# Start-up rework of the recommendation ranker: bias-row loads moved to the sync queue behind the first-layer weights, and the cross-layer constants computed inside the first step

A Trainium2 kernel in raw Bass, reviewed for correctness before it was run.

## The reference

~~~python
import numpy as np
import jax
import jax.numpy as jnp
def _softmax(x, axis=-1):
    return jax.nn.softmax(x, axis=axis)
def _gelu(x):
    return jax.nn.gelu(x, approximate=True)
def _silu(x):
    return jax.nn.silu(x)
def _sigmoid(x):
    return jax.nn.sigmoid(x)
def _layernorm(x, axis=-1, eps=1e-05):
    m = jnp.mean(x, axis=axis, keepdims=True)
    v = jnp.var(x, axis=axis, keepdims=True)
    return (x - m) / jnp.sqrt(v + eps)
def _scatter_add(tgt, idx, src, axis=0):
    return tgt.at[idx].add(src)
def _segment_sum(src, seg, n):
    return jax.ops.segment_sum(src, seg, n)
kernel_name = 'mk_rec_standalone_d1_rec_r8_72999e'
def setup_inputs(seed: int=0):
    np.random.seed(seed)
    _w = jnp.asarray
    def _rec_inputs():
        import jax
        import jax.numpy as jnp
        _rk = jax.random.key(seed)
        r_ids = jnp.stack([jax.random.randint(jax.random.fold_in(jax.random.fold_in(_rk, 1), 0), (2048,), 449, 999945, jnp.int32), jax.random.randint(jax.random.fold_in(jax.random.fold_in(_rk, 1), 1), (2048,), 18, 999839, jnp.int32), jax.random.randint(jax.random.fold_in(jax.random.fold_in(_rk, 1), 2), (2048,), 611, 999903, jnp.int32), jax.random.randint(jax.random.fold_in(jax.random.fold_in(_rk, 1), 3), (2048,), 200, 999716, jnp.int32), jax.random.randint(jax.random.fold_in(jax.random.fold_in(_rk, 1), 4), (2048,), 1, 999701, jnp.int32), jax.random.randint(jax.random.fold_in(jax.random.fold_in(_rk, 1), 5), (2048,), 64, 999919, jnp.int32), jax.random.randint(jax.random.fold_in(jax.random.fold_in(_rk, 1), 6), (2048,), 28, 999409, jnp.int32), jax.random.randint(jax.random.fold_in(jax.random.fold_in(_rk, 1), 7), (2048,), 49, 999881, jnp.int32), jax.random.randint(jax.random.fold_in(jax.random.fold_in(_rk, 1), 8), (2048,), 81, 999921, jnp.int32), jax.random.randint(jax.random.fold_in(jax.random.fold_in(_rk, 1), 9), (2048,), 341, 999959, jnp.int32), jax.random.randint(jax.random.fold_in(jax.random.fold_in(_rk, 1), 10), (2048,), 145, 999885, jnp.int32), jax.random.randint(jax.random.fold_in(jax.random.fold_in(_rk, 1), 11), (2048,), 1564, 999830, jnp.int32), jax.random.randint(jax.random.fold_in(jax.random.fold_in(_rk, 1), 12), (2048,), 427, 999549, jnp.int32), jax.random.randint(jax.random.fold_in(jax.random.fold_in(_rk, 1), 13), (2048,), 331, 999050, jnp.int32), jax.random.randint(jax.random.fold_in(jax.random.fold_in(_rk, 1), 14), (2048,), 3, 999906, jnp.int32), jax.random.randint(jax.random.fold_in(jax.random.fold_in(_rk, 1), 15), (2048,), 62, 999689, jnp.int32), jax.random.randint(jax.random.fold_in(jax.random.fold_in(_rk, 1), 16), (2048,), 30, 999653, jnp.int32), jax.random.randint(jax.random.fold_in(jax.random.fold_in(_rk, 1), 17), (2048,), 574, 999883, jnp.int32), jax.random.randint(jax.random.fold_in(jax.random.fold_in(_rk, 1), 18), (2048,), 275, 999449, jnp.int32), jax.random.randint(jax.random.fold_in(jax.random.fold_in(_rk, 1), 19), (2048,), 6, 999437, jnp.int32), jax.random.randint(jax.random.fold_in(jax.random.fold_in(_rk, 1), 20), (2048,), 171, 999767, jnp.int32), jax.random.randint(jax.random.fold_in(jax.random.fold_in(_rk, 1), 21), (2048,), 782, 999991, jnp.int32), jax.random.randint(jax.random.fold_in(jax.random.fold_in(_rk, 1), 22), (2048,), 11, 999726, jnp.int32), jax.random.randint(jax.random.fold_in(jax.random.fold_in(_rk, 1), 23), (2048,), 276, 999500, jnp.int32), jax.random.randint(jax.random.fold_in(jax.random.fold_in(_rk, 1), 24), (2048,), 29, 999909, jnp.int32), jax.random.randint(jax.random.fold_in(jax.random.fold_in(_rk, 1), 25), (2048,), 42, 124982, jnp.int32)], axis=1)
        return r_ids
    r_ids = _rec_inputs()
    def _L0_rec_setup():
        import jax, jax.numpy as jnp
        import numpy as np
        B, F, E, H = (512, 26, 64, 125000)
        D = F * E
        key = jax.random.key(seed)
        ks = jax.random.split(key, 12)
        s = 0.02
        return {'ids': jax.random.randint(ks[0], (B, F), 0, H), 'emb': jax.random.normal(ks[1], (H, E), jnp.float32) * s, 'cross_w': jax.random.normal(ks[2], (3, D), jnp.float32) * s, 'cross_b': jnp.zeros((3, D), jnp.float32), 'w1': jax.random.normal(ks[3], (D, 1024), jnp.float32) * s, 'b1': jnp.zeros((1024,), jnp.float32), 'w2': jax.random.normal(ks[4], (1024, 512), jnp.float32) * s, 'b2': jnp.zeros((512,), jnp.float32), 'w3': jax.random.normal(ks[5], (512, 256), jnp.float32) * s, 'b3': jnp.zeros((256,), jnp.float32), 'out_w': jax.random.normal(ks[6], (D + 256, 1), jnp.float32) * s, 'out_b': jnp.zeros((), jnp.float32)}
    _L0_rec_all = _L0_rec_setup()
    _L0_rec_in = {k: v for k, v in _L0_rec_all.items() if k in ('emb', 'cross_w', 'cross_b', 'w1', 'b1', 'w2', 'b2', 'w3', 'b3', 'out_w', 'out_b')}
    del _L0_rec_all
    return {'r_ids': r_ids, 'L0_rec_emb': _L0_rec_in['emb'], 'L0_rec_cross_w': _L0_rec_in['cross_w'], 'L0_rec_cross_b': _L0_rec_in['cross_b'], 'L0_rec_w1': _L0_rec_in['w1'], 'L0_rec_b1': _L0_rec_in['b1'], 'L0_rec_w2': _L0_rec_in['w2'], 'L0_rec_b2': _L0_rec_in['b2'], 'L0_rec_w3': _L0_rec_in['w3'], 'L0_rec_b3': _L0_rec_in['b3'], 'L0_rec_out_w': _L0_rec_in['out_w'], 'L0_rec_out_b': _L0_rec_in['out_b']}
def reference(r_ids, L0_rec_emb, L0_rec_cross_w, L0_rec_cross_b, L0_rec_w1, L0_rec_b1, L0_rec_w2, L0_rec_b2, L0_rec_w3, L0_rec_b3, L0_rec_out_w, L0_rec_out_b):
    import jax
    import jax.numpy as jnp
    def _L0_rec_ref(ids, emb, cross_w, cross_b, w1, b1, w2, b2, w3, b3, out_w, out_b):
        import jax, jax.numpy as jnp
        import numpy as np
        B, F, E, H = (512, 26, 64, 125000)
        D = F * E
        x0 = emb[ids].reshape(ids.shape[0], -1)
        x = x0
        for i in range(cross_w.shape[0]):
            s = x @ cross_w[i]
            x = x0 * s[:, None] + cross_b[i] + x
        h = jax.nn.relu(x0 @ w1 + b1)
        h = jax.nn.relu(h @ w2 + b2)
        h = jax.nn.relu(h @ w3 + b3)
        logit = jnp.concatenate([x, h], axis=1) @ out_w + out_b
        return jax.nn.sigmoid(logit)
    y = _L0_rec_ref(r_ids, L0_rec_emb, L0_rec_cross_w, L0_rec_cross_b, L0_rec_w1, L0_rec_b1, L0_rec_w2, L0_rec_b2, L0_rec_w3, L0_rec_b3, L0_rec_out_w, L0_rec_out_b)
    return y
_drawn_inputs = setup_inputs
def setup_inputs(seed=0):
    import zlib
    import numpy as np
    out = dict(_drawn_inputs(seed))
    spreads = {'L0_rec_cross_b': (0.0, 0.8),
     'L0_rec_b1': (0.0, 0.8),
     'L0_rec_b2': (0.0, 0.8),
     'L0_rec_b3': (0.0, 0.494)}
    factors = {'L0_rec_emb': 8.0,
     'L0_rec_cross_w': 8.0,
     'L0_rec_w1': 8.0,
     'L0_rec_w2': 8.0,
     'L0_rec_w3': 8.0}
    for name, (base, spread) in spreads.items():
        noise = np.random.default_rng([zlib.crc32(name.encode()), seed]).standard_normal(out[name].shape)
        drawn = base * np.exp(spread * noise) if base else spread * noise
        out[name] = jnp.asarray(drawn.astype(out[name].dtype))
    for name, factor in factors.items():
        out[name] = (out[name] * factor).astype(out[name].dtype)
    return out
~~~

## The kernel before

This version passed the check below.

~~~python
import concourse.bass as bass
from concourse import mybir
from contextlib import ExitStack
def dcn_ranker_kernel(nc, r_ids, emb, cross_w, cross_b, w1, b1, w2, b2, w3, b3, out_w, out_b, out):
    F32 = mybir.dt.float32
    F32R = mybir.dt.float32r
    I32 = mybir.dt.int32
    ALU = mybir.AluOpType
    ACT = mybir.ActivationFunctionType
    P = 128
    B, F = r_ids.shape
    H, E = emb.shape
    D = F * E
    N1, N2, N3 = w1.shape[1], w2.shape[1], w3.shape[1]
    CROSS = cross_w.shape[0]
    TILES = B // P
    K1, K2, K3 = D // P, N1 // P, N2 // P
    VECS = CROSS + 1
    W1C = N1 + VECS
    FPK = P // E
    SIZES = [4, 4, 3, 2]
    NG = len(SIZES)
    GROUPS = [list(range(sum(SIZES[:g]), sum(SIZES[:g + 1]))) for g in range(NG)]
    assert sum(SIZES) == K1
    NF = [len(g) * FPK for g in GROUPS]
    F0 = [g[0] * FPK for g in GROUPS]
    cut = -(-W1C // 3)
    cut += cut % 2
    PIECES = [(0, cut), (cut, W1C - (W1C - cut) // 2), (W1C - (W1C - cut) // 2, W1C)]
    assert all((b - a) % 2 == 0 and 256 <= b - a <= 512 for a, b in PIECES)
    HB = N1 // P // 2
    assert N1 % P == 0 and N2 == 4 * P and N3 <= 512 and NG % 2 == 0 and HB * P <= 512
    STAGE = N1
    W2K, W3K = STAGE // N2, STAGE // N3
    LOADS = [("w1", k, 1) for k in range(K1)]
    LOADS += [("w2", k, W2K) for k in range(0, K2, W2K)]
    LOADS += [("w3", k, W3K) for k in range(0, K3, W3K)]
    SLOTS = 4
    W2_SPLIT = K1 + K2 // W2K
    SPLITS = [range(0, 7), range(7, 12), range(12, 16), range(16, len(LOADS))]
    assert all(GROUPS[g][-1] < SPLITS[g].stop for g in range(NG))
    ctx = ExitStack()
    with ctx:
        def sb(name, shape, dt=F32):
            return ctx.enter_context(nc.sbuf_tensor(name, shape, dt))
        def pb(name):
            return ctx.enter_context(nc.psum_tensor(name, [P, 512], F32))
        def sem(name):
            return ctx.enter_context(nc.semaphore(name))
        w1_hi, w1_lo = sb("w1_hi", [P, K1, W1C], F32R), sb("w1_lo", [P, K1, W1C], F32R)
        w2_hi, w2_lo = sb("w2_hi", [P, K2, N2], F32R), sb("w2_lo", [P, K2, N2], F32R)
        w3_hi, w3_lo = sb("w3_hi", [P, K3, N3], F32R), sb("w3_lo", [P, K3, N3], F32R)
        stage = sb("stage", [P, SLOTS, STAGE])
        h1, h2, h3 = stage[:, 2, :], stage[:, 3, 0:N2], stage[:, 3, N2:N2 + N3]
        b1_rows, b2_rows, b3_rows = sb("b1_rows", [P, N1]), sb("b2_rows", [P, N2]), sb("b3_rows", [P, N3])
        out_w_rows = sb("out_w_rows", [P, N3])
        out_b_rows = sb("out_b_rows", [P, 1])
        x_raw = sb("x_raw", [P, D])
        xT_hi, xT_lo = sb("xT_hi", [P, K1, P], F32R), sb("xT_lo", [P, K1, P], F32R)
        h1T_hi, h1T_lo = sb("h1T_hi", [P, K2, P], F32R), sb("h1T_lo", [P, K2, P], F32R)
        h2T_hi, h2T_lo = sb("h2T_hi", [P, K3, P], F32R), sb("h2T_lo", [P, K3, P], F32R)
        ids = sb("ids", [P, TILES * F], I32)
        idx = sb("idx", [P, TILES * F], I32)
        tile_idx = sb("tile_idx", [P, F], I32)
        assert D - 2 * TILES * F >= NF[0] * E
        clamped, wrap = x_raw[:, D - TILES * F:D], x_raw[:, D - 2 * TILES * F:D - TILES * F]
        VR = (2 * CROSS + 1) * K1
        vec_rows = sb("vec_rows", [VR, P])
        vec_cols = sb("vec_cols", [P, VR])
        identity = sb("identity", [P, P])
        ones = sb("ones", [P, P])
        bias_sums = sb("bias_sums", [P, CROSS, K1])
        products = sb("products", [P, K1])
        partials = sb("partials", [P, CROSS])
        consts = sb("consts", [P, CROSS])
        dots = sb("dots", [P, TILES, VECS])
        h3_dots = sb("h3_dots", [P, TILES])
        scale = sb("scale", [P, TILES])
        term = sb("term", [P, TILES])
        logits = sb("logits", [P, TILES])
        result = sb("result", [P, TILES])
        table = sb("table", [P, 1])
        l1_bank = [pb(f"l1_bank{i}") for i in range(3)]
        l23_bank = pb("l23_bank")
        x_bank = [pb(f"x_bank{i}") for i in range(2)]
        h_bank = [pb(f"h_bank{i}") for i in range(2)]
        ids_loaded = sem("ids_loaded")
        vecs_loaded = sem("vecs_loaded")
        rows_loaded = sem("rows_loaded")
        stage_loaded = [sem(f"stage_loaded{i}") for i in range(SLOTS)]
        hi_split = sem("hi_split")
        weights_split = sem("weights_split")
        identity_set = sem("identity_set")
        ones_set = sem("ones_set")
        vecs_transposed = sem("vecs_transposed")
        vec_cols_ready = sem("vec_cols_ready")
        cross_hi_ready = sem("cross_hi_ready")
        cross_ready = sem("cross_ready")
        partials_ready = sem("partials_ready")
        consts_summed = sem("consts_summed")
        gathered = [sem(f"gathered{g}") for g in range(NG)]
        gather_begun = sem("gather_begun")
        idx_ready = sem("idx_ready")
        x_transposed = sem("x_transposed")
        xT_hi_ready = sem("xT_hi_ready")
        xT_ready = sem("xT_ready")
        l1_done = sem("l1_done")
        h1_ready = sem("h1_ready")
        h1_transposed = sem("h1_transposed")
        h1T_hi_ready = sem("h1T_hi_ready")
        h1T_ready = sem("h1T_ready")
        l2_done = sem("l2_done")
        h2_ready = sem("h2_ready")
        h2_transposed = sem("h2_transposed")
        h2T_hi_ready = sem("h2T_hi_ready")
        h2T_ready = sem("h2T_ready")
        l3_done = sem("l3_done")
        h3_ready = sem("h3_ready")
        h3_read = sem("h3_read")
        chained = sem("chained")
        logits_ready = sem("logits_ready")
        result_ready = sem("result_ready")
        stored = sem("stored")
        block = ctx.enter_context(nc.Block())
        @block.sync
        def _(sync):
            sync.dma_start(ids[:, :], r_ids.rearrange("(p t) f -> p (t f)", p=P)).then_inc(ids_loaded, 16)
            for n, (name, k, m) in enumerate(LOADS):
                if n >= SLOTS:
                    sync.wait_ge(weights_split, n - SLOTS + 1)
                src = {"w1": w1, "w2": w2, "w3": w3}[name][k * P:(k + m) * P, :]
                dst = stage[:, n % SLOTS, :]
                if m > 1:
                    src = src.rearrange("(m p) c -> p m c", m=m)
                    dst = dst.rearrange("p (m c) -> p m c", m=m)
                sync.dma_start(dst, src).then_inc(stage_loaded[n % SLOTS], 16)
            sync.wait_ge(result_ready, 1)
            sync.dma_start(out[:, 0].rearrange("(p t) -> p t", p=P), result[:, :]).then_inc(stored, 16)
            sync.wait_ge(stored, 16)
        @block.gpsimd
        def _(pool):
            pool.memset(identity[:, :], 0.0).then_inc(identity_set, 1)
            pool.wait_ge(identity_set, 1)
            pool.affine_select(out=identity[:, :], in_=identity[:, :], compare_op=ALU.not_equal, fill=1.0,
                               base=0, pattern=[[-1, P]], channel_multiplier=1).then_inc(identity_set, 1)
            pool.memset(ones[:, :], 1.0).then_inc(ones_set, 1)
            with pool.Fori(0, TILES) as t:
                for g in range(NG):
                    pool.wait_ge(idx_ready, NG * t + g + 1)
                    pool.sem_inc(gather_begun, 1)
                    for f in range(F0[g], F0[g] + NF[g]):
                        pool.indirect_dma_start(
                            out=x_raw[:, f * E:(f + 1) * E], out_offset=None, in_=emb,
                            in_offset=bass.IndirectOffsetOnAxis(ap=tile_idx[:, f:f + 1], axis=0),
                        ).then_inc(gathered[g], 16)
        @block.scalar
        def _(act):
            act.dma_start(vec_rows[0:CROSS * K1, :], cross_w.rearrange("v (k p) -> (v k) p", p=P)).then_inc(vecs_loaded, 16)
            act.dma_start(vec_rows[CROSS * K1:VECS * K1, :],
                          out_w[0:D, 0].rearrange("(k p) -> k p", p=P)).then_inc(vecs_loaded, 16)
            act.dma_start(vec_rows[VECS * K1:VR, :], cross_b.rearrange("v (k p) -> (v k) p", p=P)).then_inc(vecs_loaded, 16)
            for rows, src in ((b1_rows, b1), (b2_rows, b2), (b3_rows, b3), (out_b_rows, out_b)):
                act.dma_start(rows[:, :], src.rearrange("(o n) -> o n", o=1).broadcast_to([P, src.shape[0]])).then_inc(rows_loaded, 16)
            act.dma_start(out_w_rows[:, :],
                          out_w[D:D + N3, 0].rearrange("(o n) -> o n", o=1).broadcast_to([P, N3])).then_inc(rows_loaded, 16)
            act.wait_ge(ones_set, 1)
            act.activation(table[:, :], ones[:, 0:1], ACT.Sigmoid)
            def split_hi(n):
                name, k, m = LOADS[n]
                act.wait_ge(stage_loaded[n % SLOTS], 16 * (n // SLOTS + 1))
                dst = {"w1": w1_hi, "w2": w2_hi, "w3": w3_hi}[name][:, k:k + m, 0:STAGE // m]
                src = stage[:, n % SLOTS, :].rearrange("p (m c) -> p m c", m=m)
                act.activation(dst, src, ACT.Copy).then_inc(hi_split, 1)
            def x_hi(t, g):
                act.wait_ge(x_transposed, NG * t + g + 1)
                ks, n = GROUPS[g], len(GROUPS[g])
                act.activation(xT_hi[:, ks[0]:ks[0] + n, :].rearrange("p k b -> p (k b)"),
                               x_bank[g % 2][:, 0:n * P], ACT.Copy).then_inc(xT_hi_ready, 1)
            def h1_hi(t):
                for half in range(2):
                    act.wait_ge(h1_transposed, 2 * t + half + 1)
                    act.activation(h1T_hi[:, half * HB:(half + 1) * HB, :].rearrange("p k b -> p (k b)"),
                                   h_bank[half][:, 0:HB * P], ACT.Relu).then_inc(h1T_hi_ready, 1)
            def h2_hi(t):
                act.wait_ge(h2_transposed, t + 1)
                act.activation(h2T_hi[:, :, :].rearrange("p k b -> p (k b)"), h_bank[0][:, 0:K3 * P],
                               ACT.Relu).then_inc(h2T_hi_ready, 1)
            def first_step():
                for g in range(NG):
                    for n in SPLITS[g]:
                        split_hi(n)
                    x_hi(0, g)
                h1_hi(0)
                x_hi(1, 0)
            def step(t, h2_of=None):
                x_hi(t, 1)
                if h2_of is not None:
                    h2_hi(h2_of)
                x_hi(t, 2)
                x_hi(t, 3)
                x_hi(t + 1, 0)
                h1_hi(t)
            def last_step(t):
                x_hi(t, 1)
                h2_hi(t - 2)
                x_hi(t, 2)
                x_hi(t, 3)
                h2_hi(t - 1)
                h1_hi(t)
                h2_hi(t)
            act.wait_ge(vecs_transposed, 1)
            act.activation(vec_cols[:, :], h_bank[0][:, 0:VR], ACT.Copy).then_inc(vec_cols_ready, 1)
            act.wait_ge(vec_cols_ready, 1)
            act.activation(w1_hi[:, :, N1:W1C], vec_cols[:, 0:VECS * K1].rearrange("p (v k) -> p k v", v=VECS),
                           ACT.Copy).then_inc(cross_hi_ready, 1)
            first_step()
            step(1)
            with act.Fori(2, TILES - 1) as t:
                step(t, h2_of=t - 2)
            last_step(TILES - 1)
            act.wait_ge(logits_ready, 1)
            act.activation(result[:, :], logits[:, :], ACT.Sigmoid).then_inc(result_ready, 1)
        @block.vector
        def _(dve):
            links = [0]
            def link(instruction):
                links[0] += 1
                instruction.then_inc(chained, 1)
                dve.wait_ge(chained, links[0])
            def split_lo(n):
                name, k, m = LOADS[n]
                dve.wait_ge(hi_split, n + 1)
                hi, lo = {"w1": (w1_hi, w1_lo), "w2": (w2_hi, w2_lo), "w3": (w3_hi, w3_lo)}[name]
                src = stage[:, n % SLOTS, :].rearrange("p (m c) -> p m c", m=m)
                dve.tensor_tensor(lo[:, k:k + m, 0:STAGE // m], src, hi[:, k:k + m, 0:STAGE // m].bitcast(F32),
                                  ALU.subtract).then_inc(weights_split, 1)
            def copy_idx(t, g):
                dve.tensor_copy(tile_idx[:, F0[g]:F0[g] + NF[g]], idx[:, bass.ds(t * F + F0[g], NF[g])]).then_inc(idx_ready, 1)
            def x_lo(t, g, next_tile=True):
                dve.wait_ge(xT_hi_ready, NG * t + g + 1)
                ks, n = GROUPS[g], len(GROUPS[g])
                dve.tensor_tensor(xT_lo[:, ks[0]:ks[0] + n, :].rearrange("p k b -> p (k b)"), x_bank[g % 2][:, 0:n * P],
                                  xT_hi[:, ks[0]:ks[0] + n, :].rearrange("p k b -> p (k b)").bitcast(F32),
                                  ALU.subtract).then_inc(xT_ready, 1)
                if next_tile:
                    copy_idx(t + 1, g)
            def relu_lo(bank, cols, hi, lo, done):
                dve.scalar_tensor_tensor(out=lo, in0=bank[:, 0:cols], scalar=0.0, in1=hi.bitcast(F32),
                                         op0=ALU.max, op1=ALU.subtract).then_inc(done, 1)
            def l1_out(t):
                dve.wait_ge(l1_done, t + 1)
                for (a, b), bank in zip(PIECES, l1_bank):
                    e = min(b, N1)
                    last = dve.tensor_tensor(h1[:, a:e], bank[:, 0:e - a], b1_rows[:, a:e], ALU.add)
                a = PIECES[-1][0]
                dve.tensor_copy(dots[:, bass.ds(t, 1), :].rearrange("p t v -> p (t v)"),
                                l1_bank[-1][:, N1 - a:W1C - a]).then_inc(h1_ready, 1)
            def l2_out(t):
                dve.wait_ge(l2_done, t + 1)
                dve.tensor_tensor(h2[:, :], l23_bank[:, 0:N2], b2_rows[:, :], ALU.add).then_inc(h2_ready, 1)
            def l3_out(t):
                dve.wait_ge(l3_done, t + 1)
                dve.tensor_tensor(h3[:, :], l23_bank[:, 0:N3], b3_rows[:, :], ALU.add).then_inc(h3_ready, 1)
                dve.wait_ge(h3_ready, t + 1)
                dve.scalar_tensor_tensor(out=h3[:, :], in0=h3[:, :], scalar=0.0, in1=out_w_rows[:, :], op0=ALU.max,
                                         op1=ALU.mult, accum_out=h3_dots[:, bass.ds(t, 1)]).then_inc(h3_read, 1)
            def h1_lo(t):
                for half in range(2):
                    dve.wait_ge(h1T_hi_ready, 2 * t + half + 1)
                    part = slice(half * HB, (half + 1) * HB)
                    relu_lo(h_bank[half], HB * P, h1T_hi[:, part, :].rearrange("p k b -> p (k b)"),
                            h1T_lo[:, part, :].rearrange("p k b -> p (k b)"), h1T_ready)
            def h2_lo(t):
                dve.wait_ge(h2T_hi_ready, t + 1)
                relu_lo(h_bank[0], K3 * P, h2T_hi[:, :, :].rearrange("p k b -> p (k b)"),
                        h2T_lo[:, :, :].rearrange("p k b -> p (k b)"), h2T_ready)
            def cross_consts():
                b = vec_cols[:, VECS * K1:VR].rearrange("p (v k) -> p v k", v=CROSS)
                link(dve.tensor_copy(bias_sums[:, 0, :], b[:, 0, :]))
                for i in range(1, CROSS):
                    link(dve.tensor_tensor(bias_sums[:, i, :], bias_sums[:, i - 1, :], b[:, i, :], ALU.add))
                for i in range(CROSS):
                    link(dve.tensor_tensor_reduce(out=products[:, :], in0=bias_sums[:, i, :],
                                                  in1=vec_cols[:, (i + 1) * K1:(i + 2) * K1], scale=1.0, scalar=0.0,
                                                  op0=ALU.mult, op1=ALU.add, accum_out=partials[:, i:i + 1]))
                dve.tensor_copy(products[:, 0:1], partials[:, 0:1]).then_inc(partials_ready, 1)
                dve.wait_ge(consts_summed, 1)
                link(dve.tensor_copy(consts[:, :], h_bank[1][:, 0:CROSS]))
            def first_step():
                for g in range(NG):
                    for n in SPLITS[g]:
                        split_lo(n)
                    x_lo(0, g)
                dve.wait_ge(weights_split, len(LOADS))
                l1_out(0)
                h1_lo(0)
                x_lo(1, 0)
                l2_out(0)
            def step(t, behind=True, before_last=False):
                x_lo(t, 1)
                if behind:
                    h2_lo(t - 2)
                x_lo(t, 2)
                if behind:
                    l3_out(t - 2)
                x_lo(t, 3)
                x_lo(t + 1, 0, next_tile=not before_last)
                l1_out(t)
                if behind:
                    l2_out(t - 1)
                h1_lo(t)
            def last_step(t):
                x_lo(t, 1, next_tile=False)
                h2_lo(t - 2)
                x_lo(t, 2, next_tile=False)
                l3_out(t - 2)
                x_lo(t, 3, next_tile=False)
                l2_out(t - 1)
                h2_lo(t - 1)
                l1_out(t)
                h1_lo(t)
                l3_out(t - 1)
                l2_out(t)
                h2_lo(t)
                l3_out(t)
            def to_indices(a, b):
                c, w = clamped[:, a:b], wrap[:, a:b]
                link(dve.tensor_scalar(c, ids[:, a:b], float(-H), float(H - 1), ALU.max, ALU.min))
                link(dve.tensor_scalar(w, c, 0.0, float(H), ALU.is_lt, ALU.mult))
                link(dve.tensor_tensor(idx[:, a:b], c, w, ALU.add))
            dve.wait_ge(ids_loaded, 16)
            to_indices(0, F)
            copy_idx(0, 0)
            to_indices(F, TILES * F)
            for g in range(1, NG):
                copy_idx(0, g)
            dve.wait_ge(cross_hi_ready, 1)
            dve.tensor_tensor(w1_lo[:, :, N1:W1C], vec_cols[:, 0:VECS * K1].rearrange("p (v k) -> p k v", v=VECS),
                              w1_hi[:, :, N1:W1C].bitcast(F32), ALU.subtract).then_inc(cross_ready, 1)
            cross_consts()
            dve.wait_ge(rows_loaded, 5 * 16)
            T = TILES - 1
            first_step()
            step(1, behind=False)
            with dve.Fori(2, T - 1) as t:
                step(t)
            step(T - 1, before_last=True)
            last_step(T)
            link(dve.tensor_scalar(scale[:, :], dots[:, :, 0], 1.0, None, ALU.add))
            for i in range(1, CROSS):
                link(dve.tensor_tensor(term[:, :], scale[:, :], dots[:, :, i], ALU.mult))
                link(dve.scalar_tensor_tensor(out=scale[:, :], in0=term[:, :], scalar=consts[:, i - 1:i], in1=scale[:, :],
                                              op0=ALU.add, op1=ALU.add))
            link(dve.tensor_tensor(term[:, :], scale[:, :], dots[:, :, CROSS], ALU.mult))
            dve.wait_ge(h3_read, TILES)
            link(dve.scalar_tensor_tensor(out=term[:, :], in0=term[:, :], scalar=consts[:, CROSS - 1:CROSS],
                                          in1=h3_dots[:, :], op0=ALU.add, op1=ALU.add))
            dve.tensor_scalar(logits[:, :], term[:, :], out_b_rows[:, 0:1], None, ALU.add).then_inc(logits_ready, 1)
        @block.tensor
        def _(pe):
            def three_passes(bank_of, hi, lo, w_hi, w_lo, k, last_k):
                for n, (x, w) in enumerate(((hi, w_hi), (hi, w_lo), (lo, w_hi))):
                    for bank, a, b in bank_of:
                        done = pe.matmul(bank[:, 0:b - a], x[:, k, :], w[:, k, a:b],
                                         start=(k == 0 and n == 0), stop=(k == last_k and n == 2))
                return done
            def transpose_x(t, g):
                if not (isinstance(t, int) and NG * t + g < 2):
                    pe.wait_ge(xT_ready, NG * t + g - 1)
                pe.wait_ge(gathered[g], 16 * NF[g] * (t + 1))
                for i, k in enumerate(GROUPS[g]):
                    done = pe.transpose(x_bank[g % 2][:, i * P:(i + 1) * P], x_raw[:, k * P:(k + 1) * P], identity[:, :])
                done.then_inc(x_transposed, 1)
            def l1(t, g, first=False):
                if g == 0 and not first:
                    pe.wait_ge(h1_ready, t)
                pe.wait_ge(xT_ready, NG * t + g + 1)
                for k in GROUPS[g]:
                    if first:
                        pe.wait_ge(weights_split, k + 1)
                    done = three_passes([(l1_bank[i], a, b) for i, (a, b) in enumerate(PIECES)],
                                        xT_hi, xT_lo, w1_hi, w1_lo, k, K1 - 1)
                if g == NG - 1:
                    done.then_inc(l1_done, 1)
            def transpose_h1(t):
                pe.wait_ge(h1_ready, t + 1)
                for half in range(2):
                    for i in range(HB):
                        k = half * HB + i
                        done = pe.transpose(h_bank[half][:, i * P:(i + 1) * P], h1[:, k * P:(k + 1) * P], identity[:, :])
                    done.then_inc(h1_transposed, 1)
            def l2(t, first=False):
                if first:
                    pe.wait_ge(weights_split, W2_SPLIT)
                else:
                    pe.wait_ge(h3_ready, t)
                pe.wait_ge(h1T_ready, 2 * t + 2)
                for k in range(K2):
                    done = three_passes([(l23_bank, 0, N2)], h1T_hi, h1T_lo, w2_hi, w2_lo, k, K2 - 1)
                done.then_inc(l2_done, 1)
            def transpose_h2(t, bank_read):
                pe.wait_ge(h2_ready, t + 1)
                if bank_read is not None:
                    pe.wait_ge(h1T_ready, bank_read)
                for i in range(K3):
                    done = pe.transpose(h_bank[0][:, i * P:(i + 1) * P], h2[:, i * P:(i + 1) * P], identity[:, :])
                done.then_inc(h2_transposed, 1)
            def l3(t):
                pe.wait_ge(h2T_ready, t + 1)
                for k in range(K3):
                    done = three_passes([(l23_bank, 0, N3)], h2T_hi, h2T_lo, w3_hi, w3_lo, k, K3 - 1)
                done.then_inc(l3_done, 1)
            def first_step():
                transpose_x(0, 0)
                for g in range(NG):
                    l1(0, g, first=True)
                    if g < NG - 1:
                        transpose_x(0, g + 1)
                transpose_h1(0)
                l2(0, first=True)
                transpose_x(1, 0)
            def step(t, behind=True):
                transpose_x(t, 1)
                l1(t, 0)
                if behind:
                    transpose_h2(t - 2, bank_read=2 * t - 1)
                transpose_x(t, 2)
                l1(t, 1)
                if behind:
                    l3(t - 2)
                transpose_x(t, 3)
                l1(t, 2)
                transpose_x(t + 1, 0)
                l1(t, 3)
                if behind:
                    l2(t - 1)
                transpose_h1(t)
            def last_step(t):
                transpose_x(t, 1)
                l1(t, 0)
                transpose_h2(t - 2, bank_read=2 * t - 1)
                transpose_x(t, 2)
                l1(t, 1)
                l3(t - 2)
                transpose_x(t, 3)
                l1(t, 2)
                l2(t - 1)
                l1(t, 3)
                transpose_h2(t - 1, bank_read=None)
                pe.wait_ge(h2T_ready, t)
                transpose_h1(t)
                l3(t - 1)
                l2(t)
                transpose_h2(t, bank_read=2 * t + 1)
                l3(t)
            pe.wait_ge(identity_set, 2)
            pe.wait_ge(vecs_loaded, 3 * 16)
            pe.transpose(h_bank[0][:, 0:VR], vec_rows[:, :], identity[0:VR, 0:VR]).then_inc(vecs_transposed, 1)
            pe.wait_ge(ones_set, 1)
            pe.wait_ge(partials_ready, 1)
            pe.matmul(h_bank[1][:, 0:CROSS], ones[:, :], partials[:, :], start=True, stop=True).then_inc(consts_summed, 1)
            pe.wait_ge(cross_ready, 1)
            first_step()
            step(1, behind=False)
            with pe.Fori(2, TILES - 1) as t:
                step(t)
            last_step(TILES - 1)
_INS = ["r_ids", "L0_rec_emb", "L0_rec_cross_w", "L0_rec_cross_b", "L0_rec_w1", "L0_rec_b1", "L0_rec_w2", "L0_rec_b2",
        "L0_rec_w3", "L0_rec_b3", "L0_rec_out_w", "L0_rec_out_b"]
def kernel(**inputs):
    import numpy as _np
    import concourse.bacc as _bacc
    from concourse import mybir as _mybir
    from concourse.bass_utils import run_bass_kernel_spmd as _run
    nc = _bacc.Bacc("TRN2", target_bir_lowering=False, num_devices=1)
    arrays, args = {}, []
    for name in _INS:
        a = _np.ascontiguousarray(inputs[name])
        if a.ndim == 0:
            a = a.reshape(1)
        arrays[f"in_{name}"] = a
        args.append(nc.dram_tensor(f"in_{name}", a.shape, _mybir.dt.from_np(a.dtype), kind="ExternalInput").ap())
    rows = inputs["r_ids"].shape[0]
    args.append(nc.dram_tensor("out_0", (rows, 1), _mybir.dt.float32, kind="ExternalOutput").ap())
    dcn_ranker_kernel(nc, *args)
    r = _run(nc, [arrays], core_ids=[0])
    return r.results[0]["out_0"]
~~~

## The change

The change shortens the prologue before the first tile's matmuls. The five broadcast row loads leave the scalar queue and are issued from sync after the last w1 load, since nothing needs them before the first layer-one output. The cross-bias constants move into the first step: VectorE forms the partial sums after the first batch of weight splits, and TensorE sums them over partitions once tile 0's layer one has been issued. A separate `sums` tile feeds `partials` through one copy, and a new semaphore `consts_ready` hands `h_bank[1]` back to TensorE.

~~~diff
--- before.py
+++ after.py
@@ -70,9 +70,9 @@
         identity = sb("identity", [P, P])
         ones = sb("ones", [P, P])
         bias_sums = sb("bias_sums", [P, CROSS, K1])
         products = sb("products", [P, K1])
-        partials = sb("partials", [P, CROSS])
+        sums, partials = sb("sums", [P, CROSS]), sb("partials", [P, CROSS])
         consts = sb("consts", [P, CROSS])
         dots = sb("dots", [P, TILES, VECS])
         h3_dots = sb("h3_dots", [P, TILES])
         scale = sb("scale", [P, TILES])
@@ -97,8 +97,9 @@
         cross_hi_ready = sem("cross_hi_ready")
         cross_ready = sem("cross_ready")
         partials_ready = sem("partials_ready")
         consts_summed = sem("consts_summed")
+        consts_ready = sem("consts_ready")
         gathered = [sem(f"gathered{g}") for g in range(NG)]
         gather_begun = sem("gather_begun")
         idx_ready = sem("idx_ready")
         x_transposed = sem("x_transposed")
@@ -133,8 +134,11 @@
                 if m > 1:
                     src = src.rearrange("(m p) c -> p m c", m=m)
                     dst = dst.rearrange("p (m c) -> p m c", m=m)
                 sync.dma_start(dst, src).then_inc(stage_loaded[n % SLOTS], 16)
+                if n == K1 - 1:
+                    for rows, vec in ((b1_rows, b1), (b2_rows, b2), (b3_rows, b3), (out_w_rows, out_w[D:D + N3, 0]), (out_b_rows, out_b)):
+                        sync.dma_start(rows[:, :], vec.rearrange("(o n) -> o n", o=1).broadcast_to([P, rows.shape[1]])).then_inc(rows_loaded, 16)
             sync.wait_ge(result_ready, 1)
             sync.dma_start(out[:, 0].rearrange("(p t) -> p t", p=P), result[:, :]).then_inc(stored, 16)
             sync.wait_ge(stored, 16)
         @block.gpsimd
@@ -158,12 +162,8 @@
             act.dma_start(vec_rows[0:CROSS * K1, :], cross_w.rearrange("v (k p) -> (v k) p", p=P)).then_inc(vecs_loaded, 16)
             act.dma_start(vec_rows[CROSS * K1:VECS * K1, :],
                           out_w[0:D, 0].rearrange("(k p) -> k p", p=P)).then_inc(vecs_loaded, 16)
             act.dma_start(vec_rows[VECS * K1:VR, :], cross_b.rearrange("v (k p) -> (v k) p", p=P)).then_inc(vecs_loaded, 16)
-            for rows, src in ((b1_rows, b1), (b2_rows, b2), (b3_rows, b3), (out_b_rows, out_b)):
-                act.dma_start(rows[:, :], src.rearrange("(o n) -> o n", o=1).broadcast_to([P, src.shape[0]])).then_inc(rows_loaded, 16)
-            act.dma_start(out_w_rows[:, :],
-                          out_w[D:D + N3, 0].rearrange("(o n) -> o n", o=1).broadcast_to([P, N3])).then_inc(rows_loaded, 16)
             act.wait_ge(ones_set, 1)
             act.activation(table[:, :], ones[:, 0:1], ACT.Sigmoid)
             def split_hi(n):
                 name, k, m = LOADS[n]
@@ -281,17 +281,20 @@
                     link(dve.tensor_tensor(bias_sums[:, i, :], bias_sums[:, i - 1, :], b[:, i, :], ALU.add))
                 for i in range(CROSS):
                     link(dve.tensor_tensor_reduce(out=products[:, :], in0=bias_sums[:, i, :],
                                                   in1=vec_cols[:, (i + 1) * K1:(i + 2) * K1], scale=1.0, scalar=0.0,
-                                                  op0=ALU.mult, op1=ALU.add, accum_out=partials[:, i:i + 1]))
-                dve.tensor_copy(products[:, 0:1], partials[:, 0:1]).then_inc(partials_ready, 1)
-                dve.wait_ge(consts_summed, 1)
-                link(dve.tensor_copy(consts[:, :], h_bank[1][:, 0:CROSS]))
+                                                  op0=ALU.mult, op1=ALU.add, accum_out=sums[:, i:i + 1]))
+                dve.tensor_copy(partials[:, :], sums[:, :]).then_inc(partials_ready, 1)
             def first_step():
                 for g in range(NG):
                     for n in SPLITS[g]:
                         split_lo(n)
+                    if g == 0:
+                        cross_consts()
                     x_lo(0, g)
+                dve.wait_ge(consts_summed, 1)
+                dve.tensor_copy(consts[:, :], h_bank[1][:, 0:CROSS]).then_inc(consts_ready, 1)
+                dve.wait_ge(rows_loaded, 5 * 16)
                 dve.wait_ge(weights_split, len(LOADS))
                 l1_out(0)
                 h1_lo(0)
                 x_lo(1, 0)
@@ -336,17 +339,16 @@
                 copy_idx(0, g)
             dve.wait_ge(cross_hi_ready, 1)
             dve.tensor_tensor(w1_lo[:, :, N1:W1C], vec_cols[:, 0:VECS * K1].rearrange("p (v k) -> p k v", v=VECS),
                               w1_hi[:, :, N1:W1C].bitcast(F32), ALU.subtract).then_inc(cross_ready, 1)
-            cross_consts()
-            dve.wait_ge(rows_loaded, 5 * 16)
             T = TILES - 1
             first_step()
             step(1, behind=False)
             with dve.Fori(2, T - 1) as t:
                 step(t)
             step(T - 1, before_last=True)
             last_step(T)
+            dve.wait_ge(consts_ready, 1)
             link(dve.tensor_scalar(scale[:, :], dots[:, :, 0], 1.0, None, ALU.add))
             for i in range(1, CROSS):
                 link(dve.tensor_tensor(term[:, :], scale[:, :], dots[:, :, i], ALU.mult))
                 link(dve.scalar_tensor_tensor(out=scale[:, :], in0=term[:, :], scalar=consts[:, i - 1:i], in1=scale[:, :],
@@ -415,8 +417,12 @@
                 for g in range(NG):
                     l1(0, g, first=True)
                     if g < NG - 1:
                         transpose_x(0, g + 1)
+                pe.wait_ge(ones_set, 1)
+                pe.wait_ge(partials_ready, 1)
+                pe.matmul(h_bank[1][:, 0:CROSS], ones[:, :], partials[:, :], start=True, stop=True).then_inc(consts_summed, 1)
+                pe.wait_ge(consts_ready, 1)
                 transpose_h1(0)
                 l2(0, first=True)
                 transpose_x(1, 0)
             def step(t, behind=True):
@@ -455,11 +461,8 @@
                 l3(t)
             pe.wait_ge(identity_set, 2)
             pe.wait_ge(vecs_loaded, 3 * 16)
             pe.transpose(h_bank[0][:, 0:VR], vec_rows[:, :], identity[0:VR, 0:VR]).then_inc(vecs_transposed, 1)
-            pe.wait_ge(ones_set, 1)
-            pe.wait_ge(partials_ready, 1)
-            pe.matmul(h_bank[1][:, 0:CROSS], ones[:, :], partials[:, :], start=True, stop=True).then_inc(consts_summed, 1)
             pe.wait_ge(cross_ready, 1)
             first_step()
             step(1, behind=False)
             with pe.Fori(2, TILES - 1) as t:
~~~

## The check

The check is the build for the chip, then a run in the instruction-level simulator with its race detector on. The run must end, and the outputs must be finite and agree with the reference within bounds. The ways it can end:

A. it passes
B. a data race: two accesses to the same memory (SBUF, PSUM or DRAM) that nothing orders, a PSUM bank conflict among them
C. a semaphore race: a wait that different increments can meet, or an increment or clear that is not ordered with a wait and can change what the wait sees
D. deadlock or hang: instructions wait on each other for ever, whether the build finds the cycle, the simulator stops, or the run times out
E. NaN or inf turns up in an output or on the way
F. wrong values: finite, but they differ from the reference by more than the check allows
G. a read of memory that was never written or still holds another tile's data, or an access out of bounds
H. the build refuses the kernel: no space, an operand or instruction that the hardware rules do not allow, or a check of the builder such as low-precision accumulation
I. the chip stops the program with an error

## The review, before the run

**`h_bank[1]`, the place that deserves the least trust.** TensorE writes it with the ones matmul, now after `l1(0, 3)`. VectorE reads it after `dve.wait_ge(consts_summed, 1)`. The next writer is `transpose_h1(0)`, second half, which sits behind `pe.wait_ge(consts_ready, 1)`, and the VectorE copy itself carries that increment. Nothing else uses this bank earlier, because the vector transpose goes to `h_bank[0]`. Write, read and rewrite are all ordered. The matmul has `start=True`, so stale accumulation bits do not matter.

**Cycle between TensorE and VectorE.**
- VectorE blocks on `consts_summed` only after `x_lo(0, 3)`, so `xT_ready` is already 4 and `weights_split` is already 18.
- TensorE needs `xT_ready >= 4`, `weights_split >= 13` and `partials_ready >= 1` to reach and issue the matmul. All of these precede VectorE's block.
- `x_lo(0, 3)` needs ScalarE's `x_hi(0, 3)`, which follows `split_hi(17)`. Load 17 waits for `weights_split >= 14`, reached inside group 2, whose splits run to n = 15.
- `transpose_x(0, 3)` needs `xT_ready >= 2` and follows `l1(0, 2)`, which needs `weights_split >= 11`.
- `cross_consts()` no longer waits on TensorE, so placing it before `x_lo(0, 0)` adds only delay. No cycle remains.

**`sums` and `partials`.** The three `tensor_tensor_reduce` calls write separate columns of `sums`. Each is linked, so both `products` and `sums` are settled before `dve.tensor_copy(partials[:, :], sums[:, :])`. That copy is the only writer of `partials`, and it increments `partials_ready`. TensorE reads all three columns behind that wait.

**`chained` counts.** `to_indices` gives 6 links and `cross_consts` now gives 6 (three for the bias sums, three reductions). The tail gives 7, for 19 in all. Emission order equals program order, and no link lies in the `Fori` body, so the Python counter matches the semaphore.

**`consts`.** It is written once with `consts_ready`. The tail has `dve.wait_ge(consts_ready, 1)` before the first `consts[:, i - 1:i]` scalar read. One increment serves two waiters, and nothing clears it.

**Row loads.** Five DMAs at 16 each give 80, matching `dve.wait_ge(rows_loaded, 5 * 16)`. Waiting for the full total avoids the hazard that the Trainium skill's "DMA: Bandwidth & Descriptors" describes when transfers in flight share a semaphore, where one's early increments fill another's count. The wait precedes `l1_out(0)`, the first reader of any row tile; the splits and `x_lo` use none. The DMAs are issued after load 12, which itself needs only `weights_split >= 9`. Shapes are 1024, 512, 256, 256 and 1, equal to the source lengths. The loop names `rows` and `vec` do not disturb `n`, `src` or `dst`.

**Ordering lost by the removals.**
- TensorE formerly passed `partials_ready` before the first step. It still passes `cross_ready`, which covers the vector columns of both w1 halves and the ScalarE read of `h_bank[0]`.
- The scratch views in `x_raw` start at column 832. Group 0 gathers only columns 0 to 511, and later groups wait on `idx_ready` after `to_indices`.
- VectorE's cross-column write of `w1_lo` now runs into `split_lo(0)` without links between. The columns are disjoint (1024 to 1027 against 0 to 1023). ScalarE already does the same on `w1_hi` in the version that passed.

**Stage reuse.** `h1` overlays slot 2. `dve.wait_ge(weights_split, len(LOADS))` still stands before `l1_out(0)`, and the last slot-2 load is n = 14.

**Space.** The tiles total about 210,864 bytes per partition before padding. The Trainium skill's "SBUF — State Buffer" gives roughly 208 KiB usable, which is 212,992. `sums` adds 12 bytes. PSUM still uses eight banks.

**Numerics and initialisation.** The constants go through the same fp32 operations, with one extra exact copy. `sums`, `partials` and `consts` are fully written before any read.

The remaining doubt is `rows.shape[1]` on an SBUF handle, and detector subtleties in the new ordering.

A 93%, B 2%, C 1%, D 1%, E 0.5%, F 0.5%, G 0.5%, H 1%, I 0.5%

Forecast: A.

## The result

The version passed the check.

## Which parts matter

Each of these was run through the same check:

- the change without its part at lines 162 to 288 (from `for rows, src in ((b1_rows, b1), (b2_rows, b2), (b3_rows, b3), (out_b_`) of the kernel before: deadlocked ("DeadlockException: Deadlock detected! / simulate(): machine quiescent with 18 timeline(s) still parked — deadlock: /   core 0 I-111: parked on SemWait { wait: SyncWait { sync_type: semaphore, id: 123, ant_name: Some("idx_ready"), wait_mode: sem_ge_reg, wait_value: None, wait_reg: Some("Pool_tmp_108") }, receive_overhead_ns: 8 }")
- the change without its part at lines 419 to 461 (from `transpose_h1(0)`) of the kernel before: passed the check

## Why

The hard part of this change is the order between VectorE and TensorE in the first step, and two lines placed far apart keep it free of a cycle.

**The wait that left `cross_consts`.** On VectorE, `cross_consts()` now runs after `split_lo` of group 0 and before `x_lo(0, 0)`. On TensorE, the ones matmul that increments `consts_summed` now follows every `l1(0, g, first=True)`. The first of these waits on `pe.wait_ge(xT_ready, NG * t + g + 1)`, that is `xT_ready >= 1`, which only `x_lo(0, 0)` provides. `cross_consts()` must therefore not wait for TensorE. It ends at `dve.tensor_copy(partials[:, :], sums[:, :]).then_inc(partials_ready, 1)`, and `dve.wait_ge(consts_summed, 1)` stands after all four `x_lo(0, g)`.

The first run with a part left out decides this. Restoring lines 162 to 288 puts `dve.wait_ge(consts_summed, 1)` back inside `cross_consts`, while the new call site and the new matmul position stay. VectorE then parks ahead of `x_lo(0, 0)`. TensorE parks at `l1(0, 0)`, ahead of the matmul. Each needs what lies beyond the other's wait, and the run deadlocked.

The printed waiter, on `idx_ready`, is a consequence. Four `copy_idx(0, g)` calls satisfy the gather's four waits for tile 0. The fifth increment comes from `copy_idx(1, 0)` inside `x_lo(0, 0)`, which VectorE never reaches.

That run also restored the scalar queue's row loads beside the new ones on sync. It stopped on the deadlock, so it says nothing about the duplicated loads.

**`h_bank[1]` reuse.** The matmul writes it, VectorE copies it to `consts`, and the second half of `transpose_h1(0)` overwrites it. Two paths order the copy before the overwrite. One is `pe.wait_ge(consts_ready, 1)`. The other is `pe.wait_ge(h1_ready, t + 1)` inside `transpose_h1`, because `h1_ready` comes from `l1_out(0)`, which VectorE issues after the copy.

The second run restored the early matmul and dropped TensorE's `consts_ready` wait, and it passed. The detector thus accepts the `h1_ready` path. The late matmul position is not needed to pass the check either. Keeping the late matmul and dropping only the `consts_ready` wait was not run.

**The matmul's place before `transpose_h1(0)`.** VectorE waits for `consts_summed` before `l1_out(0)`, which increments `h1_ready`. Had the matmul been placed after `transpose_h1(0)`, TensorE would wait for `h1_ready` while VectorE waited for `consts_summed` (not run).

**Row loads.** Sync issues them after load 12, which waits for `weights_split >= 9`. `dve.wait_ge(rows_loaded, 5 * 16)` had to move as well. At its old place before `first_step()`, VectorE would have made no weight split. Sync would have stopped at load 4, which needs `weights_split >= 1`, and never reached the row loads (not run). The new place is after all the splits and before `l1_out(0)`, the first reader of a row tile.

**The constants.** Each reduction into `sums` is linked before the copy to `partials`. The `chained` count is 6 + 6 + 7 = 19 in program order. The tail waits for `consts_ready` before it reads `consts`.

The evidence does not settle whether the change is faster, nor whether the extra `sums` tile was necessary.

## On a chip

No chip run is shown. The Trainium skill's "VectorE: DVE Perf Modes" reports stale reads on trn2 between dependent VectorE instructions with no semaphore between them; by the code, every dependent pair in the moved constants chain has a link or a wait, and the copy out of `h_bank[1]` carries the increment that TensorE waits on. Whether the start-up becomes shorter rests on nothing shown.

## The review in hindsight

The forecast of A was right. The deciding step was the section on the TensorE and VectorE cycle, above all "`cross_consts()` no longer waits on TensorE, so placing it before `x_lo(0, 0)` adds only delay." The first run with a part left out put that wait back and deadlocked, as the reasoning implies.

One section was right but incomplete. `h_bank[1]` was named the place that deserves the least trust, and its reuse was closed by `pe.wait_ge(consts_ready, 1)` alone. The review did not follow `transpose_h1(0)` into its own first line, `pe.wait_ge(h1_ready, t + 1)`, which VectorE satisfies only after the copy to `consts`. The second run passed without TensorE's `consts_ready` wait, so this bank was better guarded than the review showed. The fragile spot was the position of the `consts_summed` wait relative to `x_lo(0, 0)`.

The review also did not say that the `rows_loaded` wait had to move together with the loads, though it checked that the new position works.

## What to carry to other kernels

When a producer is moved later on one engine, list every wait on its semaphore and check that each waiter has already issued everything the producer's engine needs to reach it. Here one wait left ahead of `x_lo(0, 0)` was enough to deadlock the kernel. The wait a deadlock message prints may be downstream of the cycle, so trace back from it to the two engines that hold each other. Before calling a new semaphore essential, look for an older wait that already orders the same pair, and note what that order rests on; here it is VectorE finishing the copy before the later instruction that increments `h1_ready`.
